# Layer 1 comparison and mask pipeline: the separate condition ring merged into the fp16 mask ring, with new ring depths, slot indices and waits

A Trainium2 kernel in raw Bass, reviewed for correctness before it was run.

## The reference

~~~python
import numpy as np
import jax
import jax.numpy as jnp
def _softmax(x, axis=-1):
    return jax.nn.softmax(x, axis=axis)
def _gelu(x):
    return jax.nn.gelu(x, approximate=True)
def _silu(x):
    return jax.nn.silu(x)
def _sigmoid(x):
    return jax.nn.sigmoid(x)
def _layernorm(x, axis=-1, eps=1e-5):
    m = jnp.mean(x, axis=axis, keepdims=True)
    v = jnp.var(x, axis=axis, keepdims=True)
    return (x - m) / jnp.sqrt(v + eps)
def _scatter_add(tgt, idx, src, axis=0):
    return tgt.at[idx].add(src)
def _segment_sum(src, seg, n):
    return jax.ops.segment_sum(src, seg, n)
kernel_name = 'mk_adj_preln_d2_adj_256_83421f'
def setup_inputs(seed: int = 0):
    np.random.seed(seed)
    _w = jnp.asarray
    def _rec_inputs():
        import jax
        import jax.numpy as jnp
        _gk = jax.random.key(seed)
        x = -0.0005207 + 1.001 * jax.random.normal(jax.random.fold_in(_gk, 1), (8, 2048, 256), jnp.float32)
        _a = jax.random.bernoulli(jax.random.fold_in(_gk, 2), 0.015625, (2048, 2048))
        _a = jnp.logical_or(_a, jnp.swapaxes(_a, -1, -2))
        _a = jnp.logical_or(_a, jnp.eye(2048, dtype=bool))
        adj = _a.astype(jnp.int32)
        return x, adj
    x, adj = _rec_inputs()
    def _L0_gnn_setup():
        import jax, jax.numpy as jnp
        import numpy as np
        import math
        CHUNK = 256
        NUM_HEADS = 4
        EPS = 1e-05
        key = jax.random.key(seed)
        ks = jax.random.split(key, 12)
        B, N, F = (4, 2048, 256)
        x = jax.random.normal(ks[0], (B, N, F), dtype=jnp.float32)
        adj_matrix = jax.random.randint(ks[1], (N, N), 0, 2, dtype=jnp.int32)
        s = 1.0 / math.sqrt(F)
        Wq = jax.random.normal(ks[2], (F, F), dtype=jnp.float32) * s
        bq = jnp.zeros((F,), dtype=jnp.float32)
        Wk = jax.random.normal(ks[3], (F, F), dtype=jnp.float32) * s
        bk = jnp.zeros((F,), dtype=jnp.float32)
        Wv = jax.random.normal(ks[4], (F, F), dtype=jnp.float32) * s
        bv = jnp.zeros((F,), dtype=jnp.float32)
        Wo = jax.random.normal(ks[5], (F, F), dtype=jnp.float32) * s
        bo = jnp.zeros((F,), dtype=jnp.float32)
        gamma = jnp.ones((F,), dtype=jnp.float32)
        beta = jnp.zeros((F,), dtype=jnp.float32)
        return {'x': x, 'adj_matrix': adj_matrix, 'Wq': Wq, 'bq': bq, 'Wk': Wk, 'bk': bk, 'Wv': Wv, 'bv': bv, 'Wo': Wo, 'bo': bo, 'gamma': gamma, 'beta': beta}
    _L0_gnn_all = _L0_gnn_setup()
    _L0_gnn_in = {k: v for k, v in _L0_gnn_all.items() if k in ('Wq', 'bq', 'Wk', 'bk', 'Wv', 'bv', 'Wo', 'bo', 'gamma', 'beta', )}
    del _L0_gnn_all
    def _L1_gnn_setup():
        import jax, jax.numpy as jnp
        import numpy as np
        IN_DIM = 256
        OUT_DIM = 64
        NUM_HEADS = 4
        ALPHA = 0.2
        NEG_INF = -9000000000000000.0
        key = jax.random.key(seed)
        k1, k2, k3, k4 = jax.random.split(key, 4)
        B, N = (4, 2048)
        h = jax.random.normal(k1, (B, N, IN_DIM), dtype=jnp.float32)
        adj = jax.random.randint(k2, (N, N), 0, 2, dtype=jnp.int32)
        W = jax.random.normal(k3, (IN_DIM, NUM_HEADS * OUT_DIM), dtype=jnp.float32) * (1.0 / np.sqrt(IN_DIM))
        a = jax.random.normal(k4, (2 * OUT_DIM,), dtype=jnp.float32) * (1.0 / np.sqrt(2 * OUT_DIM))
        return {'h': h, 'adj': adj, 'W': W, 'a': a}
    _L1_gnn_all = _L1_gnn_setup()
    _L1_gnn_in = {k: v for k, v in _L1_gnn_all.items() if k in ('W', 'a', )}
    del _L1_gnn_all
    return {
        "x": x,
        "adj": adj,
        "L0_gnn_Wq": _L0_gnn_in["Wq"],
        "L0_gnn_bq": _L0_gnn_in["bq"],
        "L0_gnn_Wk": _L0_gnn_in["Wk"],
        "L0_gnn_bk": _L0_gnn_in["bk"],
        "L0_gnn_Wv": _L0_gnn_in["Wv"],
        "L0_gnn_bv": _L0_gnn_in["bv"],
        "L0_gnn_Wo": _L0_gnn_in["Wo"],
        "L0_gnn_bo": _L0_gnn_in["bo"],
        "L0_gnn_gamma": _L0_gnn_in["gamma"],
        "L0_gnn_beta": _L0_gnn_in["beta"],
        "L1_gnn_W": _L1_gnn_in["W"],
        "L1_gnn_a": _L1_gnn_in["a"],
    }
def reference(x, adj, L0_gnn_Wq, L0_gnn_bq, L0_gnn_Wk, L0_gnn_bk, L0_gnn_Wv, L0_gnn_bv, L0_gnn_Wo, L0_gnn_bo, L0_gnn_gamma, L0_gnn_beta, L1_gnn_W, L1_gnn_a):
    import jax
    import jax.numpy as jnp
    def _L0_gnn_ref(x, adj_matrix, Wq, bq, Wk, bk, Wv, bv, Wo, bo, gamma, beta):
        import jax, jax.numpy as jnp
        import numpy as np
        import math
        CHUNK = 256
        NUM_HEADS = 4
        EPS = 1e-05
        B, N, Fin = x.shape
        H = NUM_HEADS
        Dout = Wq.shape[0]
        Dh = Dout // H
        Nc = N // CHUNK
        q = (x @ Wq.T + bq).reshape(B, N, H, Dh).transpose(0, 2, 1, 3)
        k = (x @ Wk.T + bk).reshape(B, N, H, Dh).transpose(0, 2, 1, 3)
        v = (x @ Wv.T + bv).reshape(B, N, H, Dh).transpose(0, 2, 1, 3)
        kc = k.reshape(B, H, Nc, CHUNK, Dh)
        vc = v.reshape(B, H, Nc, CHUNK, Dh)
        scores = jnp.einsum('bhnd,bhjcd->bhnjc', q, kc) / jnp.sqrt(jnp.asarray(Dh, dtype=q.dtype))
        scores = jnp.clip(scores, -10.0, 10.0)
        mask = adj_matrix.reshape(N, Nc, CHUNK)[None, None]
        scores = jnp.where(mask == 0, jnp.asarray(-10.0, scores.dtype), scores)
        attn = jax.nn.softmax(scores, axis=-1)
        ctx = jnp.einsum('bhnjc,bhjcd->bhnd', attn, vc)
        ctx = ctx.transpose(0, 2, 1, 3).reshape(B, N, Dout)
        out = ctx @ Wo.T + bo
        out = out + x
        mu = jnp.mean(out, axis=-1, keepdims=True)
        var = jnp.mean(jnp.square(out - mu), axis=-1, keepdims=True)
        out = (out - mu) * jax.lax.rsqrt(var + EPS) * gamma + beta
        return out
    def _L1_gnn_ref(h, adj, W, a):
        import jax, jax.numpy as jnp
        import numpy as np
        IN_DIM = 256
        OUT_DIM = 64
        NUM_HEADS = 4
        ALPHA = 0.2
        NEG_INF = -9000000000000000.0
        B, N, _ = h.shape
        H, D = (NUM_HEADS, OUT_DIM)
        q = (h @ W).reshape(B, N, H, D)
        a_src, a_dst = (a[:D], a[D:])
        e_src = jnp.einsum('bnhd,d->bnh', q, a_src)
        e_dst = jnp.einsum('bnhd,d->bnh', q, a_dst)
        e = e_src[:, :, None, :] + e_dst[:, None, :, :]
        e = jnp.where(e >= 0, e, ALPHA * e)
        mask = (adj > 0)[None, :, :, None]
        e = jnp.where(mask, e, NEG_INF)
        attn = jax.nn.softmax(e, axis=2)
        h_prime = jnp.einsum('bijh,bjhd->bihd', attn, q)
        return jax.nn.elu(h_prime.reshape(B, N, H * D))
    h = jnp.maximum(_layernorm(x, axis=-1), 0.0)
    x = x + _L0_gnn_ref(h, adj, L0_gnn_Wq, L0_gnn_bq, L0_gnn_Wk, L0_gnn_bk, L0_gnn_Wv, L0_gnn_bv, L0_gnn_Wo, L0_gnn_bo, L0_gnn_gamma, L0_gnn_beta)
    h = jnp.maximum(_layernorm(x, axis=-1), 0.0)
    x = x + _L1_gnn_ref(h, adj, L1_gnn_W, L1_gnn_a)
    return x
_drawn_inputs = setup_inputs
def setup_inputs(seed=0):
    import zlib
    import numpy as np
    out = dict(_drawn_inputs(seed))
    spreads = {'L0_gnn_bq': (0.0, 0.8),
     'L0_gnn_bk': (0.0, 0.8),
     'L0_gnn_bv': (0.0, 0.1),
     'L0_gnn_bo': (0.0, 0.401),
     'L0_gnn_gamma': (1.0, 0.2),
     'L0_gnn_beta': (0.0, 0.1)}
    factors = {'L1_gnn_a': 4.396}
    for name, (base, spread) in spreads.items():
        noise = np.random.default_rng([zlib.crc32(name.encode()), seed]).standard_normal(out[name].shape)
        drawn = base * np.exp(spread * noise) if base else spread * noise
        out[name] = jnp.asarray(drawn.astype(out[name].dtype))
    for name, factor in factors.items():
        out[name] = (out[name] * factor).astype(out[name].dtype)
    return out
~~~

## The kernel before

This version passed the check below.

Parts that the change does not touch are left out, as marked.

~~~python
import math
from contextlib import ExitStack
import concourse.bass as bass
from concourse import mybir
ALU = mybir.AluOpType
ACT = mybir.ActivationFunctionType
AX = mybir.AxisListType
F32 = mybir.dt.float32
F32R = mybir.dt.float32r
F16 = mybir.dt.float16
I32 = mybir.dt.int32
U8 = mybir.dt.uint8
RMAX = bass.bass_isa.ReduceOp.max
P = 128
B, N, F = 8, 2048, 256
H, D = 4, 64
E1 = D + 1
CHUNK = 256
NC = N // CHUNK
JC = CHUNK // P
NT = N // P
STRIP = 512
NS = N // STRIP
IT = STRIP // P
KC = F // P
STEPS = NC * H
EPS = 1e-5
CLIP = 10.0
SCALE = 1.0 / math.sqrt(D)
P_LOW = math.exp(-2 * CLIP)
LIFT = 10.0 * math.log(2.0)
# ... lines 32 to 39 left out
T_USES, K_USES, V_USES = NT // 2, NS * H // 2, NT // 2
Q_USES = H // 2
PROLOGUE_USES = T_USES + K_USES + V_USES + Q_USES
PROLOGUE_ACTS = K_USES + Q_USES
SLOTS = 3
PROBS = 4
LAG = 2
OUTS = 2
TURN_AT = 2
W_AT = 4
BACK = LAG + 1
T_AT = (26, 29)
T_LAST_AT = (10, 13)
Q_AT = (STEPS - 2, STEPS - 1)
Q_AFTER_V = (3, 5)
# ... lines 55 to 89 left out
FIRST, MIDDLE, LAST = "first", "middle", "last"
USES = {FIRST: count_uses(False), MIDDLE: count_uses(False), LAST: count_uses(True)}
BATCH_USES = len(USES[MIDDLE])
STRIP_ACTS = STEPS + Q_USES
BATCH_ACTS = NS * STRIP_ACTS + K_USES
assert BATCH_USES % SLOTS == 0
ADJ_RING = 3
ADJ_PARTS = 2
MASK_WITH_T = (1, 3)
def layer0_block(nc, x, adj, wq_t, bq, wk_t, bk, wv_t, bv, wo_t, bo, gamma, beta, x1, mask_dram):
    with ExitStack() as ctx:
        sb = lambda name, shape, dt=F32: ctx.enter_context(nc.sbuf_tensor(name, shape, dt))
        ps = lambda name, shape, dt=F32: ctx.enter_context(nc.psum_tensor(name, shape, dt))
        sem = lambda name: ctx.enter_context(nc.semaphore(name))
# ... lines 104 to 145 left out
        adj_in = [probs[:, 0:2, :, :].rearrange("p k r n -> p (k r n)").bitcast(I32),
                  probs[:, 2:4, :, :].rearrange("p k r n -> p (k r n)").bitcast(I32),
                  bound[:, :, :, :].rearrange("p k r n -> p (k r n)").bitcast(I32)]
        adj16 = [ctx_part[:, :, :, :].rearrange("p h q d -> p (h q d)").bitcast(F16),
                 ctx_sum[:, :, :, :].rearrange("p q h d -> p (q h d)").bitcast(F16)]
        ident16 = ctx_t[:, 0, 0:P // 2].bitcast(F16)
        adj_t = [o[:, :, :].rearrange("p q d -> p (q d)").bitcast(F16).rearrange("p (t n) -> p t n", n=P) for o in outs]
        adj_loaded = [sem(f"adj_loaded{k}") for k in range(ADJ_RING)]
        adj_cast = sem("adj_cast")
# ... lines 155 to 182 left out
        Y_CHAIN = 7
# ... lines 184 to 205 left out
        def acted(b, s, i):
            queries = sum(at < i for at in Q_AT) if s < NS - 1 else 0
            return PROLOGUE_ACTS + b * BATCH_ACTS + s * STRIP_ACTS + i + queries + 1
        def acted_query(b, s, qu):
# ... lines 210 to 224 left out
        def _(sp):
# ... lines 226 to 245 left out
            def batch(b, kind):
                first, last = kind == FIRST, kind == LAST
                if kind == FIRST:
                    load_ahead(1)
                else:
                    store(b - 1, NS - 1)
                    load_strip(b, NS - 1)
# ... lines 253 to 267 left out
        def _(pool):
# ... lines 269 to 329 left out
            def batch(b, kind):
                first, last = kind == FIRST, kind == LAST
                for s in range(NS):
                    has_before = s > 0 or not first
                    before = (b, s - 1) if s > 0 else (b - 1, NS - 1)
                    if has_before:
                        finish(*before, 0, 3)
# ... lines 337 to 371 left out
            finish(B - 1, NS - 1, 0, Y_CHAIN)
        @block.tensor
        def _(pe):
            pe.sem_inc(probs_used, PROBS)
            pe.wait_ge(consts_ready, 4)
            def mask_tile(m):
                pe.wait_ge(adj_cast, m + 1)
                for part in range(ADJ_PARTS):
# ... lines 380 to 383 left out
                    for t in range(per):
                        jt = part * per + t
                        last = nc.tensor.transpose(adj_t[part][:, t, :], adj16[m % 2][:, jt * P:(jt + 1) * P], ident16)
                    last.then_inc(adj_transposed, 1)
            def fill(u):
# ... lines 389 to 391 left out
            def transposes(src, normed, use, slot):
                pe.wait_ge(norm_x_done, normed)
                fill(use)
                for t in range(2):
                    for c in range(KC):
                        last = nc.tensor.transpose(slot[:, c, t * P:(t + 1) * P], src[:, t, c * P:(c + 1) * P], ident[:, :])
                last.then_inc(slot_filled, 1)
            def keys(s, hp, turned, use, slot):
# ... lines 400 to 402 left out
                for c in range(KC):
                    last = nc.tensor.matmul(slot[:, 0, :], wk_s[:, c, hp * P:(hp + 1) * P],
                                            h_t[:, c, s * STRIP:(s + 1) * STRIP],
                                            start=(c == 0), stop=(c == KC - 1))
                last.then_inc(slot_filled, 1)
            def make_values(k, use, slot):
                fill(use)
                for t in range(2):
                    for c in range(KC):
                        tile = 2 * k + t
                        last = nc.tensor.matmul(slot[:, t, 0:F], h_t[:, c, tile * P:(tile + 1) * P], wv_s[:, c, :],
                                                start=(c == 0), stop=(c == KC - 1))
                last.then_inc(slot_filled, 1)
            def queries(strip, qu, use, slot):
                fill(use)
                for c in range(KC):
                    last = nc.tensor.matmul(slot[:, 0, :], wq_s[:, c, qu * P:(qu + 1) * P],
                                            h_t[:, c, strip * STRIP:(strip + 1) * STRIP],
                                            start=(c == 0), stop=(c == KC - 1))
                last.then_inc(slot_filled, 1)
            def turn(g, use, slot):
                pe.wait_ge(ctx_added, (g + 1) * (STEPS - H))
                fill(use)
                for c in range(KC):
                    for q in range(IT):
                        last = nc.tensor.transpose(slot[:, c, q * P:(q + 1) * P],
                                                   ctx_sum[:, q, 2 * c:2 * c + 2, :].rearrange("p h d -> p (h d)"),
                                                   ident[:, :])
                last.then_inc(slot_filled, 1)
            def project(turned, use, slot):
                fill(use)
                freed(turned)
                for q in range(IT):
                    out = slot[:, q // 2, (q % 2) * F:(q % 2 + 1) * F]
                    for c in range(KC):
                        last = nc.tensor.matmul(out, ctx_t[:, c, q * P:(q + 1) * P], wo_s[:, c, :],
                                                start=(c == 0), stop=(c == KC - 1))
                last.then_inc(slot_filled, 1)
            def batch(b, kind):
                first, last = kind == FIRST, kind == LAST
                def scores(s, i):
# ... lines 444 to 449 left out
                    for r in range(JC):
                        kt = k_hl[:, h, (c * JC + r) * P:(c * JC + r + 1) * P]
                        nc.tensor.matmul(slot[:, r, :], kt, q_hl[:, h, 0, :], start=True, stop=False)
                        end = nc.tensor.matmul(slot[:, r, :], kt, q_hl[:, h, 1, :], start=False, stop=True)
                    end.then_inc(slot_filled, 1)
                def values(s, i):
# ... lines 456 to 458 left out
                    for q in range(IT):
                        for r in range(JC):
                            end = nc.tensor.matmul(outs[i % OUTS][:, q, :], probs[:, i % PROBS, r, q * P:(q + 1) * P],
                                                   v_s[:, c * JC + r, h * E1:h * E1 + P],
                                                   start=(r == 0), stop=(r == JC - 1))
                    end.then_inc(probs_used, 1)
                for s in range(NS):
                    has_before = s > 0 or not first
                    for i in range(STEPS + LAG):
# ... lines 468 to 475 left out
                        if i in t_pairs(s) and not last:
                            strip, pair = t_pairs(s)[i]
                            order = strip + 1 if strip < NS - 1 else 0
                            src = ahead if strip == NS - 1 else hs[:, tiles(strip), :]
                            transposes(src[:, 2 * pair:2 * pair + 2, :], T_USES * (b + 1) + 2 * order + pair + 1,
                                       used(b, kind, "t", strip, pair), spot(kind, "t", strip, pair))
# ... lines 482 to 597 left out
        def _(dve):
# ... lines 599 to 625 left out
            def keys(s, hp, acts, slot):
                dve.wait_ge(act_done, acts)
                for r in range(2):
                    h = 2 * hp + r
                    high = slice(r * D, (r + 1) * D)
                    low_rows = slice((1 - r) * D, (2 - r) * D)
                    cols = slice(s * STRIP, (s + 1) * STRIP)
                    last = nc.vector.scalar_tensor_tensor(k_hl[low_rows, h, cols], slot[high, 0, :],
                                                          bk_s[high, h:h + 1],
                                                          k_hl[high, h, cols].bitcast(F32), ALU.add, ALU.subtract)
                last.then_inc(slot_free, 1)
            def make_values(k, use, slot):
# ... lines 638 to 676 left out
            def batch(b, kind):
# ... lines 678 to 690 left out
                def scale(s, i):
# ... lines 692 to 694 left out
                    if c >= 2:
                        dve.wait_ge(ctx_added, g * (STEPS - H) + i - 2 * H + 1)
                    dst = ctx_sum[:, :, h, :] if c == 0 else ctx_part[:, h, :, :]
                    nc.vector.tensor_tensor(dst, outs[i % OUTS][:, :, 0:D],
                                            inv[:, i % 2, :].unsqueeze(2).to_broadcast([P, IT, D]),
# ... lines 700 to 740 left out
                for s in range(NS):
                    has_before = s > 0 or not first
                    before = (b, s - 1) if s > 0 else (b - 1, NS - 1)
                    for i in range(STEPS + BACK):
                        if i >= BACK:
# ... lines 746 to 776 left out
                            qu = Q_AFTER_V.index(k)
                            queries(qu, acted(b, NS - 1, STEPS + K_USES + qu), spot(kind, "q", 0, qu))
            mask_tile(0)
            mask_tile(1)
            dve.wait_ge(x_loaded, 16 * NS)
            statistics(xs, slice(0, NT), True)
            aggregate(1, slice(0, NT))
            mask_tile(2)
            mask_tile(3)
            dve.wait_ge(moments_done, 1)
            dve.wait_ge(rstd_done, 1)
            for t in range(NT):
                op = normalize(hs[:, t, :], xs[:, t, :], t)
                if t % 2:
                    op.then_inc(norm_x_done, 1)
            for k in range(T_USES):
                relu_t(k // 2, k % 2, t_first(k), slots[t_first(k) % SLOTS])
            dve.wait_ge(consts_loaded, 16 * len(consts))
            for n, (s, hp) in enumerate(k_order()):
                mask_tile(4 + n)
                keys(s, hp, n + 1, slots[k_first(s, hp) % SLOTS])
            for k in range(V_USES):
                if 4 + K_USES + k < NT:
                    mask_tile(4 + K_USES + k)
                make_values(k, v_first(k), slots[v_first(k) % SLOTS])
            for qu in range(Q_USES):
                queries(qu, K_USES + qu + 1, slots[q_first(qu) % SLOTS])
            batch(0, FIRST)
            with dve.Fori(1, B - 1) as b:
                batch(b, MIDDLE)
            batch(B - 1, LAST)
            copy_turned(last_turn, slots[last_turn % SLOTS])
            close(B - 1, NS - 1, last_turn + 1, slots[(last_turn + 1) % SLOTS])
            close_statistics(B - 1, NS - 1, last_turn + 1)
BF16 = mybir.dt.bfloat16
WIDE = F + 2 * H
HALF = N // 2
HT = HALF // P
HALVES = 2
UNITS = H * HALVES
BSTEPS = UNITS * NT
RING = 4
CONDS = 4
PRO = 2
T_PAIRS = IT // 2
STRIP_PRO = T_PAIRS + IT + 1
BATCH_PRO = NS * STRIP_PRO
PLAIN = 4
MIXED = 6
PAIRS = NT // 2
SUM_W = 2 * E1
PER_BANK = 3
BANKS = -(-HT // PER_BANK)
SIGN_SCALE = 2.0 ** 80
SD_ROWS = IT * 2 * H
CENTER_AT = (4, 5, 6, 9)
def layer1_block(nc, x1, w, a, out, mask_dram, s_dram, d_dram):
    with ExitStack() as ctx:
        sb = lambda name, shape, dt=F32: ctx.enter_context(nc.sbuf_tensor(name, shape, dt))
        ps = lambda name, shape, dt=F32: ctx.enter_context(nc.psum_tensor(name, shape, dt))
        sem = lambda name: ctx.enter_context(nc.semaphore(name))
        mask16 = sb("mask16", [P, NT, N], F16)
        w_s = sb("w_s", [P, KC, WIDE])
        a_s = sb("a_s", [P, 2, D])
        wide_s = sb("wide_s", [P, 2 * H * D])
        wa = wide_s[:, :].rearrange("p (k h d) -> p k h d", k=2, h=H)
        d_all = wide_s[:, 0:P * H]
        ident1 = sb("ident1", [P, P])
        lift = sb("lift", [P, 1])
        zero = sb("zero", [P, 1])
        neg_half1 = sb("neg_half1", [P, IT])
        eps1 = sb("eps1", [P, IT])
        neg_one = sb("neg_one", [P, IT])
        dve_cell = sb("dve_cell1", [P, 1])
        xs = sb("x1_s", [P, 2, IT, F])
        stats = sb("stats1", [P, IT, 6])
        moments = sb("moments1", [P, IT, 2])
        rstd = sb("rstd1", [P, 2, IT])
        mean_neg = sb("mean_neg", [P, IT])
        h_t = sb("h1_t", [P, KC, STRIP])
        q_near = sb("q_near", [P, NT, 2 * E1])
        q_far = sb("q_far", [P, 2, NT, 2 * E1])
        sd = sb("sd", [P, NT, 2, H])
        sd_rows = sb("sd_rows", [SD_ROWS, 2, P])
        d_max = sb("d_max", [P, H])
        d_top = sb("d_top", [P, H])
        z = sb("z", [P, NT, H])
        z_neg = sb("z_neg", [P, NT, H])
        z_pos = sb("z_pos", [P, NT, H])
        d_rel = sb("d_rel", [P, NT, H])
        b_big = sb("b_big", [P, NT, H])
        b_small = sb("b_small", [P, NT, H])
        a_next = sb("a_next", [P, NT, 2, H])
        a_now = sb("a_now", [P, NT, 2, H])
        d_sign = sb("d_sign", [P, NT, H])
        sign = sb("sign", [P, NT, H])
        x32 = sb("x32", [P, NT, 2, E1])
        x_plain = sb("x_plain", [P, H, PAIRS, PLAIN, E1], F16)
        x_mixed = sb("x_mixed", [P, H, PAIRS, MIXED, E1], F16)
        s_all = sb("s_all", [P, HALVES, HALF])
        cond = sb("cond", [P, CONDS, HALF], BF16)
        u = sb("u", [P, RING, HALF], F16)
        u2 = sb("u2", [P, RING // 2, HALF], F16)
        den = sb("den", [P, HT, 2])
        rc = sb("rc", [P, HT])
        rate = sb("rate", [P, HT * 2])
        t = sb("t", [P, HT * 2, D])
        v1 = t[:, 0:2 * HT:2, :]
        e = t[:, 1:2 * HT:2, :]
        o_s = sb("o_s", [P, NT, F])
        sums = [ps(f"sums{k}", [P, BANKS, STRIP]) for k in range(HALVES)]
        pro = [ps(f"pro{k}", [P, STRIP]) for k in range(PRO)]
        consts_loaded = sem("w_loaded")
        consts_ready = sem("consts1_ready")
        w_chain = sem("w_chain")
        w_ready = sem("w_ready")
        ones_ready = sem("ones_ready")
        mask_loaded = [sem("mask_loaded0"), sem("mask_loaded1")]
        x_loaded = [sem("x1_loaded0"), sem("x1_loaded1")]
        stats_done = sem("stats1_done")
        moments_done = sem("moments1_done")
        var_eps_done = sem("var_eps1_done")
        mean_neg_done = sem("mean_neg_done")
        rstd_done = sem("rstd1_done")
        centered = sem("centered")
        pro_filled = sem("pro_filled")
        pro_free = sem("pro_free")
        s_stored = [sem("s_stored0"), sem("s_stored1")]
        s_loaded = [sem("s_loaded0"), sem("s_loaded1")]
        d_max_done = sem("d_max_done")
        d_max_stored = sem("d_max_stored")
        d_all_loaded = sem("d_all_loaded")
        d_top_done = sem("d_top_done")
        zd_done = sem("zd_done")
        z_parts_done = sem("z_parts_done")
        ab_done = sem("ab_done")
        a_now_done = sem("a_now_done")
# ... lines 914 to 917 left out
        cond_ready = sem("cond_ready")
        u_made = sem("u_made")
        u2_ready = sem("u2_ready")
        u_used = sem("u_used")
        evicted = sem("evicted")
        den_parts_done = sem("den_parts_done")
# ... lines 924 to 950 left out
        def _(sp):
# ... lines 952 to 962 left out
            def load_s(b, m, guard):
# ... lines 964 to 966 left out
                if guard:
                    sp.wait_ge(cond_ready, (b * UNITS + m - 1) * NT)
                first = m % HALVES * HALF
                sp.dma_start(s_all[:, m % HALVES, :], row_on_all(s_dram[b][m // HALVES][first:first + HALF]))\
                    .then_inc(s_loaded[m % HALVES], 16)
            def spread_d(pb):
# ... lines 973 to 1016 left out
        def _(pool):
# ... lines 1018 to 1029 left out
            for half in range(HALVES):
                cols = slice(half * HALF, (half + 1) * HALF)
                pool.dma_start(mask16[:, :, cols], mask_dram[:, :, cols]).then_inc(mask_loaded[half], 16)
            def inverse_std(pb, k):
                pool.wait_ge(moments_done, pb * NS + k + 1)
# ... lines 1035 to 1044 left out
            with pool.Fori(1, B) as b:
                for k in range(NS):
                    inverse_std(b, k)
        @block.tensor
        def _(pe):
            pe.sem_inc(pro_free, PRO)
            pe.sem_inc(u_used, RING)
            pe.wait_ge(consts_ready, 2)
            pe.wait_ge(w_ready, 1)
            def fill(use):
                pe.wait_ge(pro_free, use + 1)
            def transposes(pb, k, pair):
                pe.wait_ge(centered, 2 * (pb * NS + k) + pair + 1)
                fill(t_use(pb, k, pair))
                for c in range(KC):
                    for t in range(2):
                        last = nc.tensor.transpose(bank(k, pair)[:, (c * 2 + t) * P:(c * 2 + t + 1) * P],
                                                   xs[:, k % 2, 2 * pair + t, c * P:(c + 1) * P], ident1[:, :])
                last.then_inc(pro_filled, 1)
            def project(pb, k, t):
                if t % 2 == 0:
                    pe.wait_ge(pro_free, pro_freed(t_use(pb, k, t // 2)))
                fill(q_use(pb, k, t))
                for c in range(KC):
                    last = nc.tensor.matmul(bank(k, T_PAIRS + t)[:, 0:WIDE], h_t[:, c, t * P:(t + 1) * P],
                                            w_s[:, c, :], start=(c == 0), stop=(c == KC - 1))
                last.then_inc(pro_filled, 1)
            def turn_s(pb, k):
                pe.wait_ge(pro_free, pro_freed(q_use(pb, k, IT - 1)))
                fill(s_use(pb, k))
                nc.tensor.transpose(bank(k, T_PAIRS + IT)[0:SD_ROWS, 0:P],
                                    sd[:, k * IT:(k + 1) * IT, :, :].rearrange("p t s h -> p (t s h)"),
                                    ident1[:, :]).then_inc(pro_filled, 1)
            def step(b, m, j):
                h = m // HALVES
                n = step_of(b, m, j)
                if j == 0:
                    pe.wait_ge(x_low_done, b * H + h + 1)
                    pe.wait_ge(evicted, b * UNITS + m + 1)
                i0 = (m % HALVES) * HALF
                if j % 2 == 0:
                    pe.wait_ge(u2_ready, (b * BSTEPS + m * NT + j) // 2 + 1 if isinstance(b, int)
                               else b * (BSTEPS // 2) + (m * NT + j) // 2 + 1)
                else:
                    pe.wait_ge(u_made, RING + n + 1)
                for t in range(HT):
                    group = sums[m % HALVES][:, t // PER_BANK, (t % PER_BANK) * SUM_W:(t % PER_BANK + 1) * SUM_W]
                    cols = slice(t * P, (t + 1) * P)
                    ends = j == NT - 1 and (t % PER_BANK == PER_BANK - 1 or t == HT - 1)
                    if j % 2 == 0:
                        for part in range(PLAIN):
                            side = part // 2
                            left = u[:, j % RING, cols] if side == 0 else u2[:, j // 2 % 2, cols]
                            last = nc.tensor.matmul(group[:, side * E1:(side + 1) * E1], left, x_plain[:, h, j // 2, part, :],
                                                    start=(j == 0 and t % PER_BANK == 0 and part == 0), stop=False,
                                                    skip_group_check=True)
                    else:
                        for part in range(2):
                            nc.tensor.matmul(group[:, :], u[:, j % RING, cols],
                                             x_mixed[:, h, j // 2, 2 * part:2 * part + 2, :].rearrange("p k e -> p (k e)"),
                                             start=False, stop=False, skip_group_check=True)
                        for part in range(2):
                            last = nc.tensor.matmul(group[:, E1:SUM_W], mask16[:, j, i0 + t * P:i0 + (t + 1) * P],
                                                    x_mixed[:, h, j // 2, 4 + part, :],
                                                    start=False, stop=(ends and part == 1), skip_group_check=True)
                last.then_inc(u_used, 1)
            for k in range(NS):
                for pair in range(T_PAIRS):
                    transposes(0, k, pair)
                for t in range(IT):
                    project(0, k, t)
                turn_s(0, k)
            def batch(b, last):
                for m in range(UNITS):
                    k = m - 1
                    begins = 0 <= k < NS and not last
                    ends = 0 <= k - 1 < NS and not last
                    for j in range(NT):
                        step(b, m, j)
                        if ends and j in (1, 2, 4, 6):
                            project(b + 1, k - 1, (1, 2, 4, 6).index(j))
                        if ends and j == 9:
                            turn_s(b + 1, k - 1)
                        if begins and j == 10:
                            transposes(b + 1, k, 0)
                        if begins and j == 13:
                            transposes(b + 1, k, 1)
            for b in range(B - 1):
                batch(b, False)
            batch(B - 1, True)
        @block.scalar
        def _(act):
            act.wait_ge(consts_ready, 2)
# ... lines 1138 to 1152 left out
            def keep_q(pb, odd, k, t):
# ... lines 1154 to 1159 left out
                acc = bank(k, T_PAIRS + t)
                for side, q_side in enumerate((q_near[:, tile, :], q_far[:, odd, tile, :])):
                    nc.scalar.activation(q_side.rearrange("p (h e) -> p h e", e=E1)[:, :, 0:D],
                                         acc[:, side * 2 * D:(side + 1) * 2 * D].rearrange("p (h d) -> p h d", d=D),
                                         ACT.Identity, bias=zero[:, 0:1], scale=rstd[:, k % 2, t:t + 1])
                nc.scalar.activation(sd[:, tile, :, :].rearrange("p s h -> p (s h)"), acc[:, F:WIDE], ACT.Identity,
# ... lines 1166 to 1168 left out
                    act.wait_ge(s_stored[k % 2], (pb * (NS // 2) + k // 2) * IT * 16)
                act.wait_ge(pro_filled, s_use(pb, k) + 1)
                nc.scalar.activation(sd_rows[:, k % 2, :], bank(k, T_PAIRS + IT)[0:SD_ROWS, 0:P], ACT.Copy).then_inc(pro_free, 1)
            def weights(pb):
                act.wait_ge(z_parts_done, pb + 1)
                if not (isinstance(pb, int) and pb == 0):
                    act.wait_ge(x_mul_done, pb * H)
                nc.scalar.activation(b_big[:, :, :], d_rel[:, :, :], ACT.Exp, bias=lift[:, 0:1])
                nc.scalar.activation(b_small[:, :, :], d_rel[:, :, :], ACT.Exp, bias=lift[:, 0:1], scale=0.2)
                nc.scalar.activation(a_next[:, :, 0, :], z_neg[:, :, :], ACT.Exp, bias=zero[:, 0:1], scale=0.8)
                nc.scalar.activation(a_next[:, :, 1, :], z_pos[:, :, :], ACT.Exp, bias=zero[:, 0:1], scale=-0.8)\
                    .then_inc(ab_done, 1)
            def high(pb, h, guard):
                act.wait_ge(x_mul_done, pb * H + h + 1)
                if guard:
                    act.wait_ge(u_used, RING + (pb - 1) * BSTEPS + (h + 1) * HALVES * NT)
                nc.scalar.activation(x_plain[:, h, :, 0:PLAIN:2, :], x32[:, 0:NT:2, :, :], ACT.Copy)
                nc.scalar.activation(x_mixed[:, h, :, 0:2, :], x32[:, 1:NT:2, :, :], ACT.Copy).then_inc(x_high_done, 1)
            def signs(b, first):
                if not first:
                    act.wait_ge(cond_ready, b * BSTEPS)
                act.wait_ge(pro_free, pro_freed(q_use(b, NS - 1, IT - 1)))
                nc.scalar.activation(d_sign[:, :, :], sd[:, :, 1, :], ACT.Copy, scale=SIGN_SCALE)\
                    .then_inc(d_sign_done, 1)
            def take_a(b):
                act.wait_ge(ab_done, b + 1)
                nc.scalar.activation(a_now[:, :, :, :], a_next[:, :, :, :], ACT.Copy).then_inc(a_now_done, 1)
            def compare(b, m, j):
                h = m // HALVES
                n = step_of(b, m, j)
                if j == 0:
                    act.wait_ge(s_loaded[m % HALVES], (b * (UNITS // HALVES) + m // HALVES + 1) * 16)
                    if m == 0:
                        act.wait_ge(d_sign_done, b + 1)
                act.wait_ge(u_made, n + 1 + RING - CONDS)
                nc.scalar.activation(cond[:, j % CONDS, :], s_all[:, m % HALVES, :],
                                     ACT.Relu, bias=d_sign[:, j, h:h + 1], scale=SIGN_SCALE).then_inc(cond_ready, 1)
            def exponent(b, m):
                f = b * UNITS + m
                act.wait_ge(v1_done, f + 1)
                nc.scalar.activation(e, v1, ACT.Exp, bias=neg_one[:, 0:1]).then_inc(e_done, 1)
            act.wait_ge(ones_ready, 2)
            for t in range(IT):
                center(0, 0, t)
            for k in range(NS):
                for pair in range(T_PAIRS):
                    relu_t(0, k, pair)
                if k < NS - 1:
                    for t in range(IT):
                        center(0, k + 1, t)
                for t in range(IT):
                    keep_q(0, 0, k, t)
                keep_s(0, k)
            weights(0)
            high(0, 0, False)
            def batch(b, odd, first, last):
                signs(b, first)
                for m in range(UNITS):
                    prev = (b, m - 1) if m else (b - 1, UNITS - 1)
                    has_prev = m > 0 or not first
                    k = m - 1
                    begins = 0 <= k < NS and not last
                    ends = 0 <= k - 1 < NS and not last
                    for j in range(NT):
                        compare(b, m, j)
                        if begins and j in CENTER_AT:
                            center(b + 1, k, CENTER_AT.index(j))
                        if ends and j == 0:
                            relu_t(b + 1, k - 1, 0)
                        if ends and j == 3:
# ... lines 1239 to 1259 left out
        def _(dve):
            dve.sem_inc(u_made, RING)
            dve.sem_inc(evicted, HALVES)
            dve.wait_ge(consts_ready, 1)
# ... lines 1264 to 1266 left out
            for c in range(KC):
# ... lines 1268 to 1274 left out
                for k in range(2):
                    last = nc.vector.tensor_reduce(w_s[:, c, F + k * H:F + (k + 1) * H], wa[:, k, :, :], AX.X, ALU.add)
                last.then_inc(*((w_chain, 1) if c < KC - 1 else (w_ready, 1)))
            def statistics(pb, k):
                if isinstance(pb, int) and pb == 0:
                    dve.wait_ge(res_loaded[k // 2], 16)
                    src = o_s[:, k * IT:(k + 1) * IT, :]
                else:
                    dve.wait_ge(x_loaded[k % 2], ((pb - 1) * (NS // 2) + k // 2 + 1) * 16)
                    src = xs[:, k % 2, :, :]
# ... lines 1285 to 1314 left out
            def split_z(pb):
                dve.wait_ge(zd_done, pb + 1)
                nc.vector.tensor_scalar(z_neg[:, :, :], z[:, :, :], 0.0, None, ALU.min)
                nc.vector.tensor_scalar(z_pos[:, :, :], z[:, :, :], 0.0, None, ALU.max).then_inc(z_parts_done, 1)
            def sign_b(pb):
                dve.wait_ge(ab_done, pb + 1)
                nc.vector.tensor_tensor(b_small[:, :, :], b_small[:, :, :], sign[:, :, :], ALU.mult).then_inc(b_signed, 1)
            def weigh(pb, odd, h, side):
                if side == 0:
                    if not (isinstance(pb, int) and pb == 0 and h == 0):
                        dve.wait_ge(x_part_done, 2 * (pb * H + h))
                    dve.wait_ge(b_signed, pb + 1)
                weight = (b_big, b_small)[side]
                q_h = q_near[:, :, h * E1:(h + 1) * E1] if h < 2 else q_far[:, odd, :, (h - 2) * E1:(h - 1) * E1]
                op = nc.vector.tensor_tensor(x32[:, :, side, :], q_h,
                                             weight[:, :, h].unsqueeze(2).to_broadcast([P, NT, E1]), ALU.mult)
                if side == 1:
                    op.then_inc(x_mul_done, 1)
            def low(pb, h, kind):
                if kind == 0:
                    dve.wait_ge(x_high_done, pb * H + h + 1)
                    nc.vector.tensor_tensor(x_plain[:, h, :, 1:PLAIN:2, :], x32[:, 0:NT:2, :, :], x_plain[:, h, :, 0:PLAIN:2, :],
                                            ALU.subtract).then_inc(x_part_done, 1)
                else:
                    nc.vector.tensor_tensor(x_mixed[:, h, :, 2:4, :], x32[:, 1:NT:2, :, :], x_mixed[:, h, :, 0:2, :],
                                            ALU.subtract).then_inc(x_part_done, 1)
            def back(pb, h):
                dve.wait_ge(x_part_done, 2 * (pb * H + h + 1))
                nc.vector.tensor_scalar(x_mixed[:, h, :, 4:MIXED, :], x_mixed[:, h, :, 1:4:2, :], -1.0, None, ALU.mult)\
                    .then_inc(x_low_done, 1)
            def pick(b, m, j):
                n = step_of(b, m, j)
                first = (m % HALVES) * HALF
                dve.wait_ge(cond_ready, n + 1)
                dve.wait_ge(u_used, n + 1)
                nc.vector.tensor_tensor(u[:, j % RING, :], cond[:, j % CONDS, :], mask16[:, j, first:first + HALF],
                                        ALU.min).then_inc(u_made, 1)
            def rest(b, m, j):
                n = step_of(b, m, j)
                first = (m % HALVES) * HALF
                dve.wait_ge(u_made, RING + n + 1)
                nc.vector.tensor_tensor(u2[:, j // 2 % 2, :], mask16[:, j, first:first + HALF], u[:, j % RING, :],
                                        ALU.subtract).then_inc(u2_ready, 1)
            def banks(m):
                acc = sums[m % HALVES]
                full = (BANKS - 1) * PER_BANK
                wide = acc[:, 0:BANKS - 1, 0:PER_BANK * SUM_W].rearrange("p k (q c) -> p k q c", c=E1)
                rest_ = acc[:, BANKS - 1, 0:(HT - full) * SUM_W].rearrange("p (q c) -> p q c", c=E1)
                return 2 * full, wide, rest_
            def den_parts(b, m):
                dve.wait_ge(u_used, RING + step_of(b, m, NT - 1) + 1)
                dve.wait_ge(a_now_done, b + 1)
                n, wide, rest_ = banks(m)
                first = (m % HALVES) * HT
                rates = a_now[:, first:first + HT, :, m // HALVES]
                flat = den[:, :, :].rearrange("p q s -> p (q s)")
                nc.vector.tensor_tensor(flat[:, 0:n].rearrange("p (k q) -> p k q", k=BANKS - 1), wide[:, :, :, D],
                                        rates[:, 0:n // 2, :].rearrange("p (k q) s -> p k q s", k=BANKS - 1)
                                        .rearrange("p k q s -> p k (q s)"), ALU.mult)
                nc.vector.tensor_tensor(flat[:, n:2 * HT], rest_[:, :, D], rates[:, n // 2:HT, :].rearrange("p q s -> p (q s)"),
                                        ALU.mult).then_inc(den_parts_done, 1)
            def den_sum(b, m):
                dve.wait_ge(den_parts_done, b * UNITS + m + 1)
                nc.vector.tensor_tensor(den[:, :, 0], den[:, :, 0], den[:, :, 1], ALU.add).then_inc(den_done, 1)
            def invert(b, m):
                dve.wait_ge(den_done, b * UNITS + m + 1)
                nc.vector.reciprocal(rc[:, :], den[:, :, 0]).then_inc(rc_done, 1)
            def rates_of(b, m):
                dve.wait_ge(rc_done, b * UNITS + m + 1)
                first = (m % HALVES) * HT
                nc.vector.tensor_tensor(rate[:, :].rearrange("p (q s) -> p q s", s=2), a_now[:, first:first + HT, :, m // HALVES],
                                        rc[:, :].unsqueeze(2).to_broadcast([P, HT, 2]), ALU.mult).then_inc(rate_done, 1)
            def weighted(b, m):
                dve.wait_ge(rate_done, b * UNITS + m + 1)
                n, wide, rest_ = banks(m)
                nc.vector.tensor_tensor(t[:, 0:n, :].rearrange("p (k q) d -> p k q d", k=BANKS - 1), wide[:, :, :, 0:D],
# ... lines 1391 to 1424 left out
            def batch(b, odd, first, last):
                for m in range(UNITS):
                    prev = (b, m - 1) if m else (b - 1, UNITS - 1)
                    has_prev = m > 0 or not first
                    k = m - 1
# ... lines 1430 to 1491 left out
_INS = ["x", "adj", "L0_gnn_Wq", "L0_gnn_bq", "L0_gnn_Wk", "L0_gnn_bk", "L0_gnn_Wv", "L0_gnn_bv",
        "L0_gnn_Wo", "L0_gnn_bo", "L0_gnn_gamma", "L0_gnn_beta", "L1_gnn_W", "L1_gnn_a"]
def build(nc, x, adj, wq_t, bq, wk_t, bk, wv_t, bv, wo_t, bo, gamma, beta, w, a, out):
    x1 = nc.dram_tensor("x1", [B, N, F], F32).ap()
    mask_dram = nc.dram_tensor("mask_t", [P, NT, N], U8).ap()
    s_dram = nc.dram_tensor("s_turned", [B, H, N], F32).ap()
    d_dram = nc.dram_tensor("d_tops", [B, P, H], F32).ap()
    layer0_block(nc, x, adj, wq_t, bq, wk_t, bk, wv_t, bv, wo_t, bo, gamma, beta, x1, mask_dram)
    layer1_block(nc, x1, w, a, out, mask_dram, s_dram, d_dram)
def kernel(**inputs):
# ... lines 1502 to 1506 left out
    for name in _INS:
        a = np.asarray(inputs[name])
        a = np.ascontiguousarray(a.T if name in ("L0_gnn_Wq", "L0_gnn_Wk", "L0_gnn_Wv", "L0_gnn_Wo") else a)
        if name in ("L0_gnn_bq", "L0_gnn_bk"):
            a = np.ascontiguousarray(a.reshape(H, D).T)
        arrays[f"in_{name}"] = a
        args.append(nc.dram_tensor(f"in_{name}", a.shape, mybir.dt.from_np(a.dtype), kind="ExternalInput").ap())
    args.append(nc.dram_tensor("out", [B, N, F], F32, kind="ExternalOutput").ap())
# ... lines 1515 to 1518 left out
~~~

## The change

The change removes the bf16 `cond` ring. ScalarE writes the scaled ReLU of s + d straight into a slot of `u`, and VectorE then takes the minimum with `mask16` in place. The freed space deepens `u` from 4 to 7 slots and `u2` from 2 to 3, so VectorE can run further ahead of TensorE. Because 7 and 3 do not divide a unit's step counts, slots are chosen by the global step `n` instead of `j`. The wait for a free slot moves from VectorE's `pick` to ScalarE's `compare`, and `rest` gets its own wait for a free `u2` slot.

~~~diff
--- before.py
+++ after.py
@@ -807,17 +807,16 @@
             batch(B - 1, LAST)
             copy_turned(last_turn, slots[last_turn % SLOTS])
             close(B - 1, NS - 1, last_turn + 1, slots[(last_turn + 1) % SLOTS])
             close_statistics(B - 1, NS - 1, last_turn + 1)
-BF16 = mybir.dt.bfloat16
 WIDE = F + 2 * H
 HALF = N // 2
 HT = HALF // P
 HALVES = 2
 UNITS = H * HALVES
 BSTEPS = UNITS * NT
-RING = 4
-CONDS = 4
+RING = 7
+RESTS = 3
 PRO = 2
 T_PAIRS = IT // 2
 STRIP_PRO = T_PAIRS + IT + 1
 BATCH_PRO = NS * STRIP_PRO
@@ -873,11 +872,10 @@
         x32 = sb("x32", [P, NT, 2, E1])
         x_plain = sb("x_plain", [P, H, PAIRS, PLAIN, E1], F16)
         x_mixed = sb("x_mixed", [P, H, PAIRS, MIXED, E1], F16)
         s_all = sb("s_all", [P, HALVES, HALF])
-        cond = sb("cond", [P, CONDS, HALF], BF16)
         u = sb("u", [P, RING, HALF], F16)
-        u2 = sb("u2", [P, RING // 2, HALF], F16)
+        u2 = sb("u2", [P, RESTS, HALF], F16)
         den = sb("den", [P, HT, 2])
         rc = sb("rc", [P, HT])
         rate = sb("rate", [P, HT * 2])
         t = sb("t", [P, HT * 2, D])
@@ -1093,15 +1091,15 @@
                     ends = j == NT - 1 and (t % PER_BANK == PER_BANK - 1 or t == HT - 1)
                     if j % 2 == 0:
                         for part in range(PLAIN):
                             side = part // 2
-                            left = u[:, j % RING, cols] if side == 0 else u2[:, j // 2 % 2, cols]
+                            left = u[:, n % RING, cols] if side == 0 else u2[:, n // 2 % RESTS, cols]
                             last = nc.tensor.matmul(group[:, side * E1:(side + 1) * E1], left, x_plain[:, h, j // 2, part, :],
                                                     start=(j == 0 and t % PER_BANK == 0 and part == 0), stop=False,
                                                     skip_group_check=True)
                     else:
                         for part in range(2):
-                            nc.tensor.matmul(group[:, :], u[:, j % RING, cols],
+                            nc.tensor.matmul(group[:, :], u[:, n % RING, cols],
                                              x_mixed[:, h, j // 2, 2 * part:2 * part + 2, :].rearrange("p k e -> p (k e)"),
                                              start=False, stop=False, skip_group_check=True)
                         for part in range(2):
                             last = nc.tensor.matmul(group[:, E1:SUM_W], mask16[:, j, i0 + t * P:i0 + (t + 1) * P],
@@ -1199,10 +1197,10 @@
                 if j == 0:
                     act.wait_ge(s_loaded[m % HALVES], (b * (UNITS // HALVES) + m // HALVES + 1) * 16)
                     if m == 0:
                         act.wait_ge(d_sign_done, b + 1)
-                act.wait_ge(u_made, n + 1 + RING - CONDS)
-                nc.scalar.activation(cond[:, j % CONDS, :], s_all[:, m % HALVES, :],
+                act.wait_ge(u_used, n + 1)
+                nc.scalar.activation(u[:, n % RING, :], s_all[:, m % HALVES, :],
                                      ACT.Relu, bias=d_sign[:, j, h:h + 1], scale=SIGN_SCALE).then_inc(cond_ready, 1)
             def exponent(b, m):
                 f = b * UNITS + m
                 act.wait_ge(v1_done, f + 1)
@@ -1345,16 +1343,16 @@
             def pick(b, m, j):
                 n = step_of(b, m, j)
                 first = (m % HALVES) * HALF
                 dve.wait_ge(cond_ready, n + 1)
-                dve.wait_ge(u_used, n + 1)
-                nc.vector.tensor_tensor(u[:, j % RING, :], cond[:, j % CONDS, :], mask16[:, j, first:first + HALF],
+                nc.vector.tensor_tensor(u[:, n % RING, :], u[:, n % RING, :], mask16[:, j, first:first + HALF],
                                         ALU.min).then_inc(u_made, 1)
             def rest(b, m, j):
                 n = step_of(b, m, j)
                 first = (m % HALVES) * HALF
                 dve.wait_ge(u_made, RING + n + 1)
-                nc.vector.tensor_tensor(u2[:, j // 2 % 2, :], mask16[:, j, first:first + HALF], u[:, j % RING, :],
+                dve.wait_ge(u_used, RING + n + 1 - 2 * RESTS)
+                nc.vector.tensor_tensor(u2[:, n // 2 % RESTS, :], mask16[:, j, first:first + HALF], u[:, n % RING, :],
                                         ALU.subtract).then_inc(u2_ready, 1)
             def banks(m):
                 acc = sums[m % HALVES]
                 full = (BANKS - 1) * PER_BANK
~~~

## The check

The check is the build for the chip, then a run in the instruction-level simulator with its race detector on. The run must end, and the outputs must be finite and agree with the reference within bounds. The ways it can end:

A. it passes
B. a data race: two accesses to the same memory (SBUF, PSUM or DRAM) that nothing orders, a PSUM bank conflict among them
C. a semaphore race: a wait that different increments can meet, or an increment or clear that is not ordered with a wait and can change what the wait sees
D. deadlock or hang: instructions wait on each other for ever, whether the build finds the cycle, the simulator stops, or the run times out
E. NaN or inf turns up in an output or on the way
F. wrong values: finite, but they differ from the reference by more than the check allows
G. a read of memory that was never written or still holds another tile's data, or an access out of bounds
H. the build refuses the kernel: no space, an operand or instruction that the hardware rules do not allow, or a check of the builder such as low-precision accumulation
I. the chip stops the program with an error

## The review, before the run

**Numerics of the shared buffer (least trusted).**
- `compare` runs `ACT.Relu` with `bias=d_sign[:, j, h:h + 1], scale=SIGN_SCALE`. `SIGN_SCALE` is 2^80 and `d_sign` is already scaled by it, so a positive result is about 2^80 · (s + d).
- ScalarE computes in fp32 (the Trainium skill, ScalarE: Activation LUTs), so the sum is finite inside the engine.
- The old target was bf16, whose exponent range holds 2^84 or so. The new target is `u`, declared `F16`, with a maximum of 65504.
- Even s + d = 1e-7 gives about 1.2e17. Practically every positive lane therefore becomes +inf in fp16, from step 0 of batch 0.
- The following `ALU.min` with `mask16` turns inf back into the finite mask entry. `rest` and TensorE read `u` only after `pick`, so no inf reaches a matmul or the output.
- The final values would be right. An infinity still stands in SBUF after each `compare`, and a simulator that demands finite results of every instruction stops there. No visible line clamps the value or lowers the scale.

**`u` slots, 7 deep.**
- `pe.sem_inc(u_used, RING)` gives 7, and step k raises `u_used` to 8 + k.
- `act.wait_ge(u_used, n + 1)` therefore means step n − 7 is finished, which is the previous user of slot `n % 7`.
- `rest(n − 7)` also read that slot on even steps. TensorE waits on `u2_ready` before an even step, so that read is covered.
- `pick` waits on `cond_ready` ≥ n + 1. Odd TensorE steps wait on `u_made` ≥ `RING + n + 1`, and even steps on `u2_ready`. Safe.

**`u2` slots, 3 deep.**
- `rest` waits on `RING + n + 1 - 2 * RESTS` = n + 2, which is reached when step n − 6 finishes.
- Step n − 6 is the last reader of slot `n // 2 % 3`. At n = 0 the preload of 7 already meets the wait. Safe.
- NT = 16 and BSTEPS = 128 are even, so `n` and `j` have the same parity.

**Indexing across units and batches.**
- 16 % 7 = 2 and 128 % 7 = 2, so `j % RING` would collide across units. All uses shown moved to `n`.
- TensorE's batch loop is a Python `range`. The ScalarE and VectorE batch loops are left out. A register-held `b` there would make `n % 7` and `n // 2 % 3` runtime expressions, which leaves some risk of a refused build.

**Other users of the counts.**
- `high` and `den_parts` add `RING` to their `u_used` thresholds symbolically, and the `u_made` preload uses the same constant. Consistent.
- `load_s` and `signs` use `cond_ready`, still one increment per step.

**Deadlock.**
- ScalarE could run 8 steps ahead of TensorE before (4 for `cond`, 4 for `u`). It can now run 7 ahead.
- Of the ScalarE work that TensorE waits for, `relu_t` at j = 0 and 3 and `CENTER_AT` up to 9 fall at most one step after the TensorE steps that need them. A lead of 7 is enough.
- `rest` needs step n − 6, which is weaker than the old `pick` wait on step n − 4. No cycle found in what is shown.

**Orders lost with the old waits.**
- ScalarE no longer waits directly on `u_made`, and `pick` no longer waits on `u_used`.
- `weigh`, `low`, `high` and `weights` have their own waits.
- `take_a` waits only on `ab_done`, and its call site is hidden. Its overwrite of `a_now` against VectorE's late reads for the previous batch may depend on `exponent` coming first. Small residual risk.

**Space.** Before: 8192 + 8192 + 4096 = 20480 bytes per partition. After: 14336 + 6144 = 20480. No growth.

**In-place operation.** `pick` has identical input and output patterns, element by element, both fp16. Safe.

**Uninitialised reads.** `compare` fills a whole `u` slot and `rest` a whole `u2` slot before any read. Safe.

Chances: A 0.35, B 0.04, C 0.01, D 0.03, E 0.49, F 0.02, G 0.01, H 0.04, I 0.01

Forecast: E

## The result

The version produced NaN or inf.

~~~text
NonfiniteError: u has 111087 nonfinite elements, 84.75265502929688%
~~~

## The repair

A later version passed the same check. Against the failing version:

~~~diff
--- before.py
+++ after.py
@@ -802,18 +802,19 @@
             for qu in range(Q_USES):
                 queries(qu, K_USES + qu + 1, slots[q_first(qu) % SLOTS])
             batch(0, FIRST)
             with dve.Fori(1, B - 1) as b:
                 batch(b, MIDDLE)
             batch(B - 1, LAST)
             copy_turned(last_turn, slots[last_turn % SLOTS])
             close(B - 1, NS - 1, last_turn + 1, slots[(last_turn + 1) % SLOTS])
             close_statistics(B - 1, NS - 1, last_turn + 1)
+BF16 = mybir.dt.bfloat16
 WIDE = F + 2 * H
 HALF = N // 2
 HT = HALF // P
 HALVES = 2
 UNITS = H * HALVES
 BSTEPS = UNITS * NT
 RING = 7
 RESTS = 3
 PRO = 2
@@ -868,18 +869,19 @@
         a_next = sb("a_next", [P, NT, 2, H])
         a_now = sb("a_now", [P, NT, 2, H])
         d_sign = sb("d_sign", [P, NT, H])
         sign = sb("sign", [P, NT, H])
         x32 = sb("x32", [P, NT, 2, E1])
         x_plain = sb("x_plain", [P, H, PAIRS, PLAIN, E1], F16)
         x_mixed = sb("x_mixed", [P, H, PAIRS, MIXED, E1], F16)
         s_all = sb("s_all", [P, HALVES, HALF])
         u = sb("u", [P, RING, HALF], F16)
+        cond = u[:, :, :].bitcast(BF16)
         u2 = sb("u2", [P, RESTS, HALF], F16)
         den = sb("den", [P, HT, 2])
         rc = sb("rc", [P, HT])
         rate = sb("rate", [P, HT * 2])
         t = sb("t", [P, HT * 2, D])
         v1 = t[:, 0:2 * HT:2, :]
         e = t[:, 1:2 * HT:2, :]
         o_s = sb("o_s", [P, NT, F])
         sums = [ps(f"sums{k}", [P, BANKS, STRIP]) for k in range(HALVES)]
@@ -1193,19 +1195,19 @@
                 nc.scalar.activation(a_now[:, :, :, :], a_next[:, :, :, :], ACT.Copy).then_inc(a_now_done, 1)
             def compare(b, m, j):
                 h = m // HALVES
                 n = step_of(b, m, j)
                 if j == 0:
                     act.wait_ge(s_loaded[m % HALVES], (b * (UNITS // HALVES) + m // HALVES + 1) * 16)
                     if m == 0:
                         act.wait_ge(d_sign_done, b + 1)
                 act.wait_ge(u_used, n + 1)
-                nc.scalar.activation(u[:, n % RING, :], s_all[:, m % HALVES, :],
+                nc.scalar.activation(cond[:, n % RING, :], s_all[:, m % HALVES, :],
                                      ACT.Relu, bias=d_sign[:, j, h:h + 1], scale=SIGN_SCALE).then_inc(cond_ready, 1)
             def exponent(b, m):
                 f = b * UNITS + m
                 act.wait_ge(v1_done, f + 1)
                 nc.scalar.activation(e, v1, ACT.Exp, bias=neg_one[:, 0:1]).then_inc(e_done, 1)
             act.wait_ge(ones_ready, 2)
             for t in range(IT):
                 center(0, 0, t)
             for k in range(NS):
@@ -1338,19 +1340,19 @@
                                             ALU.subtract).then_inc(x_part_done, 1)
             def back(pb, h):
                 dve.wait_ge(x_part_done, 2 * (pb * H + h + 1))
                 nc.vector.tensor_scalar(x_mixed[:, h, :, 4:MIXED, :], x_mixed[:, h, :, 1:4:2, :], -1.0, None, ALU.mult)\
                     .then_inc(x_low_done, 1)
             def pick(b, m, j):
                 n = step_of(b, m, j)
                 first = (m % HALVES) * HALF
                 dve.wait_ge(cond_ready, n + 1)
-                nc.vector.tensor_tensor(u[:, n % RING, :], u[:, n % RING, :], mask16[:, j, first:first + HALF],
+                nc.vector.tensor_tensor(u[:, n % RING, :], cond[:, n % RING, :], mask16[:, j, first:first + HALF],
                                         ALU.min).then_inc(u_made, 1)
             def rest(b, m, j):
                 n = step_of(b, m, j)
                 first = (m % HALVES) * HALF
                 dve.wait_ge(u_made, RING + n + 1)
                 dve.wait_ge(u_used, RING + n + 1 - 2 * RESTS)
                 nc.vector.tensor_tensor(u2[:, n // 2 % RESTS, :], mask16[:, j, first:first + HALF], u[:, n % RING, :],
                                         ALU.subtract).then_inc(u2_ready, 1)
             def banks(m):
~~~

## Which parts matter

Each of these was run through the same check:

- only the part of the repair at lines 811 to 811 (from `WIDE = F + 2 * H`) of the failing version: produced NaN or inf, as before
- the repair without its part at lines 1202 to 1202 (from `nc.scalar.activation(u[:, n % RING, :], s_all[:, m % HALVES, :],`) of the failing version: passed the check
- the repair without its part at lines 1347 to 1347 (from `nc.vector.tensor_tensor(u[:, n % RING, :], u[:, n % RING, :], mask16[:`) of the failing version: passed the check

## Why

**The fault.** In the failing version `compare` writes its ReLU result into a slot of `u`, which is `sb("u", [P, RING, HALF], F16)`. `pick` then reads that slot back as fp16. The scale is `SIGN_SCALE = 2.0 ** 80`, and `d_sign` is scaled by it too, so each positive lane is about 2^80 · (s + d).

The largest finite fp16 value is 65504, just under 2^16. Any s + d above about 2^-64 (5e-20) therefore overflows to infinity on the fp16 write. Lanes where the ReLU clamps become 0. The old `cond` tile was bf16, whose 8-bit exponent holds such values.

**The message.** It reports 111087 nonfinite elements, 84.75265502929688%. Dividing gives 131072 = 128 × 1024, which is P × HALF, one slot of `u`. On this arithmetic the 84.75% are lanes with positive s + d, and the rest are ReLU zeros. The slot was fully written by `compare`, so unwritten memory is not the source.

**Where the check fires.** The runs of parts point to the read in `pick`, not to the write in `compare`. The repair without its part at line 1202 keeps the fp16 write through `u[:, n % RING, :]`, infinities included, and it passed. There `pick` reads the same bytes as bf16. The fp16 infinity is 0x7C00, and as bf16 that is 2^121, a finite number.

The mirror run, without the part at line 1347, also passed. There `compare` writes bf16 and `pick` reads those bits as fp16. A value near 2^80 has bits near 0x6780, which as fp16 is 1920. An fp16 infinity or NaN would need bf16 bits of 0x7C00 or more, that is s + d near 2^41.

In both mixed runs the minimum should still pick the mask unless s + d is tiny. The positive lanes worked out above read as 2^121 and 1920, zero stays zero, and the mask comes from a `U8` tensor and cannot exceed 255. Only the pair fp16 write and fp16 read fails.

**The repair.** `cond = u[:, :, :].bitcast(BF16)` gives the same bytes a bf16 view, and `BF16 = mybir.dt.bfloat16` only makes the name available. Alone, that line changed nothing: the run still produced NaN or inf. The `compare` and `pick` lines then use the view.

By the runs, the view at either end is enough to pass. Used at both ends, it is a cure: the value is stored and read in a format that holds it, in the same memory. With the view only in `pick`, the infinity is still written and merely read under another name, so that variant silences the check. With it only in `compare`, no infinity arises, but the result leans on bf16 bits that, read as fp16, still exceed the mask.

**Not involved.** `RING = 7`, `RESTS = 3`, the `n % RING` and `n // 2 % RESTS` indices and the moved `u_used` waits stand unchanged in the version that passed.

**Not settled.** The message names neither instruction nor step. Whether the failing version would have ended with right values is not run; min(inf, mask) = mask suggests it would. A smaller `SIGN_SCALE` that keeps fp16 finite is also not run.

## On a chip

Probably only the checker objects: whether the overflow is stored as infinity or clamped to 65504, the minimum with a mask that came from a `U8` tensor yields the mask entry, and `rest` and the matmuls read `u` only after `pick`. This rests on the code's arithmetic; nothing shown states how the chip converts an overflowing fp32 result to fp16 or takes a minimum with infinity.

## The review in hindsight

The forecast was E and the result was E. The deciding step was to set the range of the new target against the scale: "Even s + d = 1e-7 gives about 1.2e17. Practically every positive lane therefore becomes +inf in fp16". That the final values could be right did not lead it back to a pass as the likeliest outcome.

One point is off. The review supposes a simulator that demands "finite results of every instruction" and so stops at `compare`. The run without the part at line 1202 shows that the fp16 write of the infinity is tolerated; the refusal fits the fp16 read in `pick`. The forecast also kept A at 0.35; the list of endings names NaN or inf "on the way" but does not say which accesses are tested.

The ring, wait and space arguments found no fault, and the later version passed with those lines unchanged.

## What to carry to other kernels

When two buffers are merged to save space, compare the dtypes, not only the bytes: bf16 and fp16 have the same size, but fp16 stops at 65504, so a value scaled by 2^80 fits only the first. A later minimum that would discard an infinity does not help under this check if that minimum must first read it; here the run ended with the message that `u` held nonfinite elements. A bitcast view of the shared bytes keeps both the saved space and the needed range, and it should be used at the write as well as at the read.
